# A change to a kernel

A Trainium2 kernel in raw Bass. Each change is traced through the code before it is run; then its result is given, and at the end why.

## The inputs

The reference program's inputs, by name, type and shape:

~~~text
x: float32 [32, 128, 128]
ctx_1024: float32 [32, 77, 128]
L0_attn_Wq: float32 [1024, 128]
L0_attn_Wk: float32 [1024, 128]
L0_attn_Wv: float32 [1024, 128]
L0_attn_Wg: float32 [8, 128]
L0_attn_bg: float32 [8]
L0_attn_Wdl: float32 [96, 128]
L0_attn_Lparam: float32 [8, 12]
L0_attn_Wo: float32 [128, 1024]
L0_attn_ln_g: float32 [128]
L0_attn_ln_b: float32 [128]
L0_xattn_Wq: float32 [128, 128]
L0_xattn_bq: float32 [128]
L0_xattn_Wk: float32 [128, 128]
L0_xattn_bk: float32 [128]
L0_xattn_Wv: float32 [128, 128]
L0_xattn_bv: float32 [128]
L0_xattn_Wo: float32 [128, 128]
L0_xattn_bo: float32 [128]
L0_ffn_norm_weight: float32 [128]
L0_ffn_gate_w: float32 [8, 128]
L0_ffn_w1: float32 [8, 256, 128]
L0_ffn_b1: float32 [8, 256]
L0_ffn_w2: float32 [8, 128, 256]
L0_ffn_b2: float32 [8, 128]
L1_attn_Wqkv: float32 [384, 128]
L1_attn_Wout: float32 [128, 128]
L1_attn_Wpos: float32 [16, 4]
L1_attn_coeffs: float32 [4, 101]
L1_xattn_ln_gamma: float32 [128]
L1_xattn_ln_beta: float32 [128]
L1_xattn_w_q: float32 [128, 1024]
L1_xattn_w_kv: float32 [128, 2048]
L1_xattn_w_out: float32 [1024, 128]
L1_xattn_b_out: float32 [128]
L1_xattn_gate: float32 [1]
L1_ffn_router_w: float32 [16, 128]
L1_ffn_gate_up_proj: float32 [16, 128, 256]
L1_ffn_down_proj: float32 [16, 128, 128]
L1_ffn_shared_gate_w: float32 [512, 128]
L1_ffn_shared_up_w: float32 [512, 128]
L1_ffn_shared_down_w: float32 [128, 512]
~~~

## The kernel

This version passes the check below. Parts that the changes do not touch are left out, as marked.

~~~python
from collections import namedtuple
from contextlib import ExitStack
import numpy as np
import concourse.bass as bass
from concourse import mybir
F32 = mybir.dt.float32
BF16 = mybir.dt.bfloat16
U32 = mybir.dt.uint32
I32 = mybir.dt.int32
ALU = mybir.AluOpType
ACT = mybir.ActivationFunctionType
AX = mybir.AxisListType
P = 128
BATCH = 32
T = 128
D = 128
M = 77
G = 4
GROUPS = BATCH // G
GT = G * T
# ... lines 21 to 34 left out
        self.engine, self.semaphore, self.i, self.per_group, self.links = engine, semaphore, i, per_group, 0
# ... lines 36 to 56 left out
        self.bank = ctx.enter_context(nc.psum_tensor("bank", [P, 8, 512], F32))
# ... lines 58 to 77 left out
    def __init__(self, core, sbuf, name, eps=LN_EPS):
        self.core, self.nc, self.eps = core, core.nc, eps
# ... lines 80 to 133 left out
        self.core, self.loads, self.landed, self.count = core, [], {}, {}
# ... lines 135 to 148 left out
TB = P // LEVELS
NB = T // TB
SMALL = H1 + LEVELS * H1
HALF = NB // 2 * H1 * TB
PAIR = G * H1
# ... lines 154 to 165 left out
def decay_constants():
# ... lines 167 to 170 left out
    spread = np.broadcast_to(of_head[:, None, :, None], (PAIR, NB // 2, H1, TB)).reshape(PAIR, HALF)
# ... lines 172 to 189 left out
def stage1(nc, core, w, a, scratch, bias_dram, waits, following):
    with ExitStack() as local:
# ... lines 192 to 217 left out
        sums = sbuf("s1_sums", [P, T])
        stationary = sbuf("s1_chosen_rows", [P, 2, G, T])
        moving = sbuf("s1_spread_rows", [P, 2, HALF])
        decay = sbuf("s1_decay", [P, 2, HALF])
        weight = sbuf("s1_weight", [P, 2, HALF])
        aT = sbuf("s1_aT", [P, 2, H1, T])
        sem = core.plain_semaphore
# ... lines 225 to 261 left out
        x_ready = sem("s1_x_ready")
        filled = sem("s1_filled")
        drained = sem("s1_drained")
        bank = core.bank
        LEVEL, SCORE, OUT = 2, 4, 6
        waits.update(x_of=lambda engine, g: engine.wait_ge(x_ready, g + 1),
# ... lines 268 to 277 left out
        def take(*user):
            place[user] = len(place)
# ... lines 280 to 285 left out
        for step in range(FIRST, LAST):
# ... lines 287 to 297 left out
            if group_at(step, SOFT) is not None:
                take("sums", group_at(step, SOFT))
# ... lines 300 to 361 left out
        def _(pool):
# ... lines 363 to 381 left out
            def operands_of(g):
                pool.wait_ge(drained, place["sums", g] + 1)
# ... lines 384 to 388 left out
                for half in range(2):
                    rows = slice(2 * half * PAIR, (2 * half + 1) * PAIR)
                    t = slice(half * (T // 2), (half + 1) * (T // 2))
                    shape = [PAIR, NB // 2, H1, TB]
                    nc.gpsimd.tensor_tensor(
                        moving[rows, g % 2, :].rearrange("p (a h b) -> p a h b", h=H1, b=TB),
                        sums[rows, t].rearrange("p (a b) -> p a b", b=TB).unsqueeze(2).to_broadcast(shape),
                        w.s1_minus_head[rows, :].unsqueeze(1).unsqueeze(3).to_broadcast(shape),
                        ALU.mult).then_inc(operands_ready, 1)
                    pool.wait_ge(operands_ready, 4 * g + half + 1)
                for half in range(2):
                    rows = slice((2 * half + 1) * PAIR, (2 * half + 2) * PAIR)
                    nc.gpsimd.tensor_tensor(
                        stationary[rows, g % 2, :, :], sums[rows, :].unsqueeze(1).to_broadcast([PAIR, G, T]),
                        w.s1_of_batch[rows, :].unsqueeze(2).to_broadcast([PAIR, G, T]),
                        ALU.mult).then_inc(operands_ready, 1)
                    pool.wait_ge(operands_ready, 4 * g + half + 3)
# ... lines 406 to 412 left out
            def add_to_x(g):
# ... lines 414 to 421 left out
                nc.gpsimd.tensor_tensor(x, x, z[:, :, :], ALU.add).then_inc(x_ready, 1)
# ... lines 423 to 427 left out
            nc.gpsimd.affine_select(out=core.ident[:, :], in_=core.ident[:, :], compare_op=ALU.not_equal, fill=1.0, base=0,
# ... lines 429 to 445 left out
        def _(act):
# ... lines 447 to 492 left out
            def keep_sums(g):
                act.wait_ge(filled, place["sums", g] + 1)
                if g:
                    act.wait_ge(operands_ready, 4 * g)
                nc.scalar.copy(sums[:, :], bank[:, ring_bank("sums", g), 0:T]).then_inc(drained, 1)
# ... lines 498 to 544 left out
        def _(dve):
# ... lines 546 to 581 left out
            def soft_of(g):
                dve.wait_ge(log_ready, g + 1)
                if g:
                    dve.wait_ge(filled, place["sums", g - 1] + 1)
# ... lines 586 to 627 left out
            def z_of(g):
                dve.wait_ge(rstd2_ready, g + 1)
                if g:
                    dve.wait_ge(x_ready, g)
# ... lines 632 to 662 left out
        def _(pe):
            def fill(*user):
                if place[user] >= len(RINGED):
                    pe.wait_ge(drained, place[user] - len(RINGED) + 1)
                return ring_bank(*user)
# ... lines 668 to 674 left out
            def flip_xn(g):
                into = fill("xnT", g)
# ... lines 677 to 683 left out
            def small_of(g):
                into = fill("small", g)
# ... lines 686 to 692 left out
            def sums_of(g):
                into = fill("sums", g)
                pe.wait_ge(rates_ready, g + 1)
                nc.tensor.matmul(bank[:, into, 0:T], rates[:, :, :].rearrange("p r c -> p (r c)"), w.upto[:, :], start=True, stop=True).then_inc(filled, 1)
            def query_of(b, c):
                into = fill("q", b, c)
# ... lines 699 to 703 left out
            def value_of(b, c):
                into = fill("v", b, c)
# ... lines 706 to 708 left out
            def logdecay_of(b):
                g, n = b // G, b % G
                pe.wait_ge(operands_ready, 4 * (g + 1))
                into = [fill("decay", b, j) for j in range(2)]
                for j in range(2):
                    rows = slice(2 * j * PAIR, 2 * (j + 1) * PAIR)
                    nc.tensor.matmul(bank[:, into[j], :], stationary[rows, g % 2, n, :], moving[rows, g % 2, :],
# ... lines 716 to 745 left out
            def filters():
                into = fill("filtered", 0)
# ... lines 748 to 750 left out
            def head_bias():
                into = fill("by_head", 0)
# ... lines 753 to 755 left out
            def flip_bias(k):
                into = fill("bias", k)
                pe.wait_ge(bias_landed, 32)
                half, first = k // 2, 4 * (k % 2)
                nc.tensor.matmul(bank[:, into, :], w.flip[:, :],
                                 reversed_bias[half][:, first:first + 4, :].rearrange("p h t -> p (h t)"), start=True,
# ... lines 762 to 798 left out
H = 16
# ... lines 800 to 805 left out
    def __init__(self, core, sbuf, name, keys, bias=None, shares=False):
        self.core, self.nc, self.keys, self.bias, self.shares = core, core.nc, keys, bias, shares
# ... lines 808 to 885 left out
LANE = P // LANES
# ... lines 887 to 901 left out
def narrow_attention(nc, core, w, s, t, before, stack, ctxT_dram=None, bias=None):
# ... lines 903 to 907 left out
    def folded(weight, first, columns):
        return weight[:, :, :].rearrange("p h d -> p (h d)")[:, first:first + columns]
# ... lines 910 to 928 left out
    sem = core.plain_semaphore
# ... lines 930 to 955 left out
    x_ready = sem(s + "_x_ready")
    bank = core.bank
# ... lines 958 to 961 left out
    def take(*user):
        place[user] = len(place)
# ... lines 964 to 1163 left out
    def by_vector(dve, piece, following=None):
# ... lines 1165 to 1216 left out
        def add_to_x(b):
# ... lines 1218 to 1221 left out
            nc.vector.tensor_tensor(x, bank[:, WORK, OUT], x, ALU.add).then_inc(x_ready, 1)
# ... lines 1223 to 1258 left out
    def by_tensor(pe, piece, following=None):
        def fill(*user):
            if place[user] >= len(FLIPS):
                pe.wait_ge(drained, place[user] - len(FLIPS) + 1)
            return flip_bank(*user)
        def fold_bias():
            into = fill("bias", 0)
            pe.wait_ge(bv_ready, 1)
            nc.tensor.matmul(bank[:, into, 0:D], bv_wide[:, :], t["o"][:, :], start=True, stop=True).then_inc(filled, 1)
        def flip_xn(g):
            into = fill("xn", g)
# ... lines 1270 to 1273 left out
        def project_k(g):
            into = fill("k", g)
# ... lines 1276 to 1281 left out
        def project_q(g):
            into = fill("q", g)
# ... lines 1284 to 1286 left out
        def project_v(g):
            into = fill("v", g)
# ... lines 1289 to 1292 left out
        def scores_of(b):
# ... lines 1294 to 1299 left out
            for r in range(LANES):
                rows = slice(LANE * r, LANE * (r + 1))
                last = nc.tensor.matmul(bank[:, SCORE + r, 0:LANES * keys],
                                        qT[rows, b % G * T:(b % G + 1) * T],
                                        own[rows, b % 2, :, :].rearrange("p j m -> p (j m)"), start=True,
                                        stop=True, tile_position=(LANE * r, 0))
            last.then_inc(scored, 1)
        def flip_p(b, part):
            pe.wait_ge(exp_ready, 2 * b + part + 1)
            for q in (2 * part, 2 * part + 1):
                into = fill("p", b, q)
# ... lines 1311 to 1314 left out
        def weigh(b):
            pe.wait_ge(drained, max(place["p", b, 3], place["v", b // G]) + 1)
            pe.wait_ge(ones_ready, 1)
            if b:
                pe.wait_ge(x_ready, b)
# ... lines 1320 to 1330 left out
        def output_of(b):
            pe.wait_ge(o_ready, b + 1)
            if b:
                pe.wait_ge(x_ready, b)
# ... lines 1335 to 1415 left out
    after = After(x_of=lambda engine, g: engine.wait_ge(x_ready, G * (g + 1)),
                  memory=lambda engine: engine.wait_ge(x_ready, BATCH), score_banks=None, work_bank=None,
# ... lines 1418 to 1440 left out
FLIGHTS = 4
# ... lines 1442 to 1454 left out
def stage3(nc, core, w, a, sorted_dram, done_dram, regions_cleared, before, stack):
# ... lines 1456 to 1482 left out
    sums = sbuf("sums", [P, E3])
    running = sbuf("running", [P, SORTED + 1, E3], BF16)
    earlier = sbuf("earlier", [P, P], BF16)
# ... lines 1486 to 1494 left out
    rows = tokens[:, 0:FLIGHTS, :, :].rearrange("p f n d -> p (f n) d")
# ... lines 1496 to 1498 left out
    def sem(name):
        return core.ctx.enter_context(nc.semaphore("s3_" + name))
# ... lines 1501 to 1528 left out
    gathered = [sem(f"gathered{k}") for k in range(2)]
# ... lines 1530 to 1533 left out
    x_ready = sem("x_ready")
    added = sem("added")
    bank = core.bank
# ... lines 1537 to 1540 left out
    def take(*user):
        turn[user] = len(turn)
# ... lines 1543 to 1551 left out
    take("rows", 0)
    take("rows", 1)
    for q in range(QUADS3):
        if q + 2 < QUADS3:
            take("rows", q + 2)
# ... lines 1557 to 1587 left out
    def by_sync(sp):
# ... lines 1589 to 1591 left out
        def load(q):
            for n in range(q * G, (q + 1) * G, 2):
                pair = nc.sync.value_load(pairs_index[0:1, n // 2:n // 2 + 1], min_val=0, max_val=ALL_ROWS ** 2 - 1)
                for k, tile in enumerate((pair & (ALL_ROWS - 1), pair >> ALL_ROWS.bit_length() - 1)):
                    sp.dma_start(rows[:, (n + k) % (FLIGHTS * G), :],
# ... lines 1597 to 1602 left out
        for q in range(QUADS3):
            if q + FLIGHTS < QUADS3:
                sp.wait_ge(filled, turn["rows", q] + 1)
# ... lines 1606 to 1611 left out
    def by_gpsimd(pool, piece, following=None):
# ... lines 1613 to 1641 left out
        def add_total(g):
# ... lines 1643 to 1645 left out
            nc.gpsimd.tensor_tensor(x, x, total[:, g % 2, :, :], ALU.add).then_inc(x_ready, 1)
# ... lines 1647 to 1677 left out
    def gather(pool, step):
# ... lines 1679 to 1688 left out
        for k in range(2):
            nc.gpsimd.indirect_dma_start(
                out=rows[:, j % 2 * 2 * G + 2 * n + k, :], out_offset=None, in_=done_dram[:, :],
                in_offset=bass.IndirectOffsetOnAxis(ap=done_index[:, b, k:k + 1], axis=0)).then_inc(gathered[j % 2], 16)
    def add_results(dve, g):
        j = g - DENSE
        dve.wait_ge(gathered[j % 2], (j // 2 + 1) * G * 2 * 16)
        dve.wait_ge(x_normed, GROUPS)
        for k in range(2):
            if k:
                dve.wait_ge(added, 2 * j + 1)
            for n in range(G):
                x = core.x[:, g * G + n, :]
                last = nc.vector.scalar_tensor_tensor(
                    out=x, in0=rows[:, j % 2 * 2 * G + 2 * n + k, :], scalar=share[:, g * G + n, k:k + 1], in1=x,
# ... lines 1704 to 1706 left out
    def by_scalar(act, piece, following=None):
# ... lines 1708 to 1749 left out
        def keep_offset(g):
            act.wait_ge(filled, turn["offset", g] + 1)
            if g >= 2:
                act.wait_ge(x_ready, g - 1)
# ... lines 1754 to 1768 left out
        def keep_rows(q):
            act.wait_ge(filled, turn["rows", q] + 1)
            if q >= 2:
                act.wait_ge(hidden_done, CHUNKS * UNITS3 + q - 1)
            nc.scalar.activation(rowsT[:, q % 2, :], bank[:, turn_bank("rows", q), :], ACT.Copy,
# ... lines 1774 to 1826 left out
    def by_vector(dve, piece, following=None):
# ... lines 1828 to 1839 left out
        def route(g):
# ... lines 1841 to 1860 left out
            if g >= DENSE:
# ... lines 1862 to 1864 left out
                link(nc.vector.tensor_reduce(sums[:, :], chosen[:, tens, :].rearrange("p n e -> p e n"), AX.X, ALU.add))
                if j == 0:
                    dve.wait_ge(constants_ready, 1)
                nc.vector.tensor_tensor(running[:, j + 1, :], running[:, j, :], sums[:, :],
# ... lines 1869 to 2000 left out
    def by_tensor(pe, piece, following=None):
        def fill(*user):
            if turn[user] >= 2:
                pe.wait_ge(drained, turn[user] - 1)
            return turn_bank(*user)
        def flip_tokens(g):
            into = fill("xnT", g)
# ... lines 2008 to 2011 left out
        def logits_of(g):
            into = fill("logits", g)
# ... lines 2014 to 2018 left out
        def flip_combine(g):
            into = fill("ahead or combine", g)
# ... lines 2021 to 2025 left out
        def count_ahead(g):
            into, j = fill("ahead or combine", g), g - DENSE
# ... lines 2028 to 2038 left out
        def count_all():
            into = fill("counts", 0)
# ... lines 2041 to 2043 left out
        def offset_of(g):
            into = fill("offset", g)
# ... lines 2046 to 2072 left out
        def flip_rows(q):
            into = fill("rows", q)
            pe.wait_ge(rows_landed[q % FLIGHTS], (q // FLIGHTS + 1) * G * 16)
            for n in range(G):
                last = nc.tensor.transpose(bank[:, into, n * T:(n + 1) * T], rows[:, (q * G + n) % (FLIGHTS * G), :],
# ... lines 2078 to 2082 left out
        def hidden_of_tiles(q, owned):
            pe.wait_ge(drained, turn["rows", q] + 1)
# ... lines 2085 to 2092 left out
        def flip_hidden(q):
            pe.wait_ge(gelu_ready, q + 1)
            for c in range(CHUNKS):
                into = fill("hidden", q, c)
# ... lines 2097 to 2196 left out
    def x_of(engine, g):
        if g < DENSE:
            engine.wait_ge(x_ready, g + 1)
# ... lines 2200 to 2202 left out
    after = After(x_of=x_of, memory=lambda engine: engine.wait_ge(core.set_back, 1),
                  score_banks=lambda pe: pe.wait_ge(biased, QUADS3),
                  work_bank=lambda pe: pe.wait_ge(out_used, LAST), gather=gather)
# ... lines 2206 to 2212 left out
    before = row[None, :] - np.arange(TAPS)[:, None]
# ... lines 2214 to 2227 left out
class Ring:
# ... lines 2229 to 2232 left out
    def take(self, *user):
        self.place[user] = len(self.place)
    def bank(self, *user):
        return RING + self.place[user] % RINGS
    def fill(self, pe, *user):
        if self.place[user] >= RINGS:
            pe.wait_ge(self.drained, self.place[user] - RINGS + 1)
        return self.bank(*user)
# ... lines 2241 to 2253 left out
def stage5(nc, core, w, ctxT_dram, route, x_from):
    with ExitStack() as local:
# ... lines 2256 to 2276 left out
        sem = core.plain_semaphore
# ... lines 2278 to 2301 left out
        x_ready = sem("s5_x_ready")
        bank = core.bank
        ring = route.ring
        take, ring_bank, place, filled, drained = ring.take, ring.bank, ring.place, ring.filled, ring.drained
# ... lines 2306 to 2438 left out
        def _(dve):
# ... lines 2440 to 2488 left out
            def add_to_x(b):
# ... lines 2490 to 2492 left out
                nc.vector.tensor_tensor(x, bank[:, OUT, 0:D], x, ALU.add).then_inc(x_ready, 1)
                if b % G == G - 1:
                    dve.wait_ge(x_ready, b + 1)
# ... lines 2496 to 2528 left out
        def _(pe):
# ... lines 2530 to 2532 left out
            def fold(k, left, right, folded):
                for pair in range(H // 4):
                    for e in range(2):
                        c, rows = H // 4 * k + pair, slice(DH5 * e, DH5 * (e + 1))
                        last = nc.tensor.matmul(fold_bank(2 * k + e)[:, pair, :], left[rows, c % PAIRS, :],
                                                right[rows, c % PAIRS, :], start=True, stop=True,
# ... lines 2539 to 2541 left out
            def flip_xn(g):
                into = ring.fill(pe, "xn", g)
# ... lines 2544 to 2547 left out
            def key_of(g, h):
                into = ring.fill(pe, "k", g, h)
# ... lines 2550 to 2554 left out
            def values_of(b, q):
                into, g = ring.fill(pe, "v", b, q), b // G
# ... lines 2557 to 2575 left out
            def flip_p(b, q):
                pe.wait_ge(share_ready, 2 * b + q // 2 + 1)
                into = ring.fill(pe, "p", b, q)
# ... lines 2579 to 2583 left out
            def weigh(b):
                pe.wait_ge(drained, max(place["p", b, QUAD - 1], place["v", b, QUAD - 1]) + 1)
                if b:
                    pe.wait_ge(x_ready, b)
                for j in range(TILES5):
                    last = nc.tensor.matmul(bank[:, OUT, 0:D], pT[:, b % 2, j, :],
                                            values(b, j // PER_QUAD)[:, j % PER_QUAD, :], start=(j == 0),
                                            stop=(j == TILES5 - 1))
                last.then_inc(weighed, 1)
            for k in range(2):
                fold(k, w.s5_wkT, w.s5_wqT, keys_folded)
            pe.wait_ge(wo_scaled, 1)
            for k in range(2, 4):
                fold(k, w.s5_wvT, w.s5_wo, values_folded)
            pe.wait_ge(kq_ready, FOLDS)
            for h in range(H):
                key_of(0, h)
            flip_xn(0)
            for step in range(BATCH + 2):
                if step < BATCH:
                    scores_of(step)
                if step >= 2:
                    weigh(step - 2)
                if 1 <= step <= BATCH:
                    for q in range(QUAD):
                        values_of(step - 1, q)
                for q in range(QUAD):
                    if 1 <= step <= BATCH:
                        flip_p(step - 1, q)
                    if heads_in(step):
                        key_of(step // G + 1, heads_in(step)[q])
                if step % G == G - 1 and step // G + 1 < GROUPS:
                    flip_xn(step // G + 1)
                route.by_tensor(pe, step)
        def x_to(engine):
            engine.wait_ge(x_ready, BATCH)
# ... lines 2620 to 2626 stand in the diff
def stage6_weights(w, a):
    w.s6_routerT = w.load("s6", "w_s6_routerT", [P, E6], a["s6_routerT"])
    w.s6_count = w.load("s6", "w_s6_count", [P, E6], a["count"].unsqueeze(0).to_broadcast([P, E6]))
    w.s6_gateup = w.load("s6", "w_s6_gateup", [P, E6, EXP6], a["s6_gateup"].rearrange("e d f -> d e f"))
    w.s6_down = w.load("s6", "w_s6_down", [P, E6, D], a["s6_down"].rearrange("e f d -> f e d"))
    w.s6_sgateT = w.load("s6", "w_s6_sgateT", [P, SHARED * P], a["s6_sgateT"])
    w.s6_supT = w.load("s6", "w_s6_supT", [P, SHARED * P], a["s6_supT"])
    w.s6_sdownT = w.load("s6", "w_s6_sdownT", [P, SHARED, D], a["s6_sdownT"].rearrange("(c p) d -> p c d", p=P))
    w.earlier = w.load("s6", "w_earlier", [P, P], a["earlier"])
    w.tile_start = w.load("s6", "w_tile_start", [1, TILES6], a["tile_start"].unsqueeze(0))
    w.owner_digit = w.load("s6", "w_owner_digit", [1, TILES6], a["owner_digit"].unsqueeze(0))
    w.row_digit = w.load("s6", "w_row_digit", [1, TILES6], a["row_digit"].unsqueeze(0))
class Routing:
    def __init__(self, core, w, stack, sorted_dram, regions_cleared):
        self.core, self.nc, self.w, self.sorted_dram = core, core.nc, w, sorted_dram
        self.regions_cleared = regions_cleared
        def sbuf(name, shape, dtype=F32):
            return stack.enter_context(core.nc.sbuf_tensor("s6_" + name, shape, dtype))
        def sem(name):
            return core.plain_semaphore("s6_" + name)
        self.ring = Ring(core)
        self.stats = sbuf("stats", [P, G, 6])
        self.moments = sbuf("moments", [P, 2, G, 2])
        self.variance = sbuf("variance", [P, G])
        self.rstd = sbuf("rstd", [P, 2, G])
        self.logits = sbuf("logits", [P, G, E6])
        self.best = sbuf("best", [P, 2, G, 8])
        self.where = sbuf("where", [P, G, 8], U32)
        self.index = sbuf("index", [P, BATCH])
        self.score = sbuf("score", [P, G])
        self.chosen = sbuf("chosen", [P, BATCH, E6], BF16)
        self.sums = sbuf("sums", [P, E6])
# ... lines 2659 to 2661 left out
        self.earlier = sbuf("earlier", [P, P], BF16)
        self.before = sbuf("before", [P, BATCH, E6])
# ... lines 2664 to 2711 left out
    def by_vector(self, dve, step):
        nc, w = self.nc, self.w
        for g, k in self.phases(step):
# ... lines 2715 to 2734 left out
            if k == 4:
# ... lines 2736 to 2754 left out
                nc.vector.tensor_reduce(self.sums[:, :], self.chosen[:, batches, :].rearrange("p n e -> p e n"), AX.X,
# ... lines 2756 to 2759 left out
                nc.vector.tensor_tensor(self.running[:, g + 1, :], self.running[:, g, :], self.sums[:, :],
# ... lines 2761 to 2807 left out
        nc, bank, ring = self.nc, self.core.bank, self.ring
# ... lines 2809 to 2828 left out
    def by_tensor(self, pe, step):
        nc, bank, ring = self.nc, self.core.bank, self.ring
        for g, k in self.phases(step):
            if k == 2:
                into = ring.fill(pe, "xnT", g)
# ... lines 2834 to 2838 left out
            if k == 3:
                into = ring.fill(pe, "logits", g)
# ... lines 2841 to 2845 left out
            if k == 5:
                into = ring.fill(pe, "before", g)
# ... lines 2848 to 2860 left out
def stage6(nc, core, w, route, out, sorted_dram, done_dram, x_from):
    with ExitStack() as local:
        def sbuf(name, shape, dtype=F32):
            return local.enter_context(nc.sbuf_tensor(name, shape, dtype))
        silu = sbuf("s6_silu", [P, 2, GT])
        shared = sbuf("s6_shared", [P, RECENT, GT])
        hidden = sbuf("s6_hidden", [P, 2, GT])
        hiddenT = sbuf("s6_hiddenT", [P, 2, GT])
        rowsT = sbuf("s6_rowsT", [P, 2, GT])
        routed = sbuf("s6_routed", [P, 2, G, D])
        rows = sbuf("s6_rows", [P, TILES6, D])
        padded = sbuf("s6_padded", [P, 2, E6], I32)
        ends = sbuf("s6_ends", [P, E6])
        starts = sbuf("s6_starts", [P, E6])
        gap = sbuf("s6_gap", [1, E6])
        place = sbuf("s6_place", [P, BATCH, E6])
        done = sbuf("s6_done", [P, BATCH])
        done_index = sbuf("s6_done_index", [P, BATCH], U32)
        passed = sbuf("s6_passed", [1, TILES6, E6 - 1])
        skipped = sbuf("s6_skipped", [1, TILES6, E6 - 1])
        owner = sbuf("s6_owner", [1, 2, TILES6])
        owners = sbuf("s6_owners", [1, 2, QUADS6, G])
        owners_index = sbuf("s6_owners_index", [1, QUADS6], I32)
        pairs = sbuf("s6_pairs", [1, 2, TILES6 // 2, 2])
        pairs_index = sbuf("s6_pairs_index", [1, TILES6 // 2], I32)
        sem = core.plain_semaphore
        gateup_done = sem("s6_gateup_done")
        silu_ready = sem("s6_silu_ready")
        hidden_ready = sem("s6_hidden_ready")
        down_done = sem("s6_down_done")
        x_ready = sem("s6_x_ready")
        settled = sem("s6_settled")
        owners_ready = sem("s6_owners_ready")
        first_rows_ready = sem("s6_first_rows_ready")
# ... lines 2895 to 2901 stand in the diff
        GATE, SUM = 0, 7
        LOADED = 6
# ... lines 2904 to 2911 stand in the diff
        def unit(chunk):
            return chunk if chunk < FIRST_SHARED else chunk + QUADS6
        def expert_unit(q):
            return FIRST_SHARED + q
        for step in range(BATCH + 2, LAST):
            route.take_turns(step)
        ring.take("total", 0)
        ring.take("rows", 0)
        ring.take("rows", 1)
        for q in range(QUADS6):
            if q + 2 < QUADS6:
                ring.take("rows", q + 2)
            if q:
# ... lines 2925 to 2930 stand in the diff
        block = core.block
        @block.sync
        def _(sp):
            x_from(sp)
            def load(q):
                for n in range(q * G, (q + 1) * G, 2):
                    pair = nc.sync.value_load(pairs_index[0:1, n // 2:n // 2 + 1], min_val=0, max_val=ALL_ROWS ** 2 - 1)
                    for k, tile in enumerate((pair & (ALL_ROWS - 1), pair >> ALL_ROWS.bit_length() - 1)):
                        sp.dma_start(rows[:, n + k, :], tiles_dram[bass.ds(tile & (ALL_ROWS - 1), 1), :, :].rearrange(
                            "k p d -> p (k d)")).then_inc(rows_landed[q], 16)
            sp.wait_ge(first_rows_ready, 1)
            for k in range(2):
                sp.wait_ge(route.dispatched[k], GROUPS // 2 * G * 16)
            for q in range(LOADED):
                load(q)
            for q in range(QUADS6):
                sp.wait_ge(ring.drained, ring.place["routed", q] + 1)
                sp.dma_start(done_dram[q * GT:(q + 1) * GT, :].rearrange("(n p) d -> p n d", p=P),
# ... lines 2949 to 2959 stand in the diff
            for step in range(BATCH + 2, LAST):
                route.by_gpsimd(pool, step)
            pool.wait_ge(done_ready, 1)
# ... lines 2963 to 2974 stand in the diff
            def silu_of(u):
                act.wait_ge(gateup_done, u + 1)
                if u >= 2:
                    act.wait_ge(hidden_ready, u - 1)
                nc.scalar.activation(silu[:, u % 2, :], bank[:, GATE + 2 * (u % 2), :],
                                     ACT.Silu).then_inc(silu_ready, 1)
            def keep_rows(q):
                act.wait_ge(ring.filled, ring.place["rows", q] + 1)
                if q >= 2:
                    act.wait_ge(gateup_done, expert_unit(q - 2) + 1)
                nc.scalar.copy(rowsT[:, q % 2, :], bank[:, ring.bank("rows", q), :]).then_inc(ring.drained, 1)
            def expert_silu(q):
                u = expert_unit(q)
                act.wait_ge(gateup_done, u + 1)
                if u >= 2:
                    act.wait_ge(hidden_ready, u - 1)
                nc.scalar.activation(silu[:, u % 2, :].rearrange("p (n f) -> p n f", f=P), gate_and_up(u)[:, :, 0:P],
                                     ACT.Silu).then_inc(silu_ready, 1)
            def keep_hidden(q):
                act.wait_ge(ring.filled, ring.place["hidden", q] + 1)
                if q >= 2:
                    act.wait_ge(ring.filled, ring.place["routed", q - 2] + 1)
                nc.scalar.copy(hiddenT[:, q % 2, :], bank[:, ring.bank("hidden", q), :]).then_inc(ring.drained, 1)
            def keep_routed(q):
                act.wait_ge(ring.filled, ring.place["routed", q] + 1)
                if q >= 2:
                    act.wait_ge(routed_stored[q % 2], 16 * (q // 2))
                nc.scalar.copy(routed[:, q % 2, :, :].rearrange("p n d -> p (n d)"),
                               bank[:, ring.bank("routed", q), :]).then_inc(ring.drained, 1)
            nc.scalar.preload_act_table_set("silu_and_others")
            for step in range(BATCH + 2, LAST):
                for s in units_in(step):
                    silu_of(unit(s))
                route.by_scalar(act, step)
            keep_rows(0)
            keep_rows(1)
            expert_silu(0)
            for q in range(QUADS6):
                if q + 1 < QUADS6:
                    expert_silu(q + 1)
                if q + 2 < QUADS6:
                    keep_rows(q + 2)
# ... lines 3017 to 3024 stand in the diff
            x_from(dve)
            def shared_of(s):
                dve.wait_ge(silu_ready, unit(s) + 1)
                if s >= RECENT:
                    dve.wait_ge(down_done, (s - RECENT) // SHARED + 1)
                nc.vector.tensor_tensor(shared[:, s % RECENT, :], bank[:, GATE + 2 * (unit(s) % 2) + 1, :],
                                        silu[:, unit(s) % 2, :], ALU.mult).then_inc(hidden_ready, 1)
            def add_shared(i):
                dve.wait_ge(down_done, i + 1)
                x = core.x[:, i * G:(i + 1) * G, :]
                nc.vector.tensor_tensor(x, bank[:, SUM, :].rearrange("p (n d) -> p n d", d=D), x,
# ... lines 3036 to 3042 stand in the diff
                nc.vector.tensor_scalar(padded[:, 0, :], bank[:, ring.bank("total", 0), 0:E6], float(P - 1), None,
                                        ALU.add).then_inc(ring.drained, 1)
                dve.wait_ge(ring.drained, ring.place["total", 0] + 1)
                nc.vector.tensor_scalar(padded[:, 1, :], padded[:, 0, :], 7, 7, ALU.logical_shift_right,
                                        ALU.logical_shift_left).then_inc(settled, 1)
                dve.wait_ge(settled, 1)
                nc.vector.tensor_tensor_scan(ends[:, :], padded[:, 1, :], route.no_rows[:, :], 0.0, ALU.add,
                                             ALU.add)
                nc.vector.tensor_scalar(gap[:, :], padded[0:1, 1, :], -1.0, float(REGION), ALU.mult,
                                        ALU.add).then_inc(settled, 1)
                dve.wait_ge(settled, 2)
                tile_start = w.tile_start[:, :].unsqueeze(2).to_broadcast([1, TILES6, E6 - 1])
                nc.vector.tensor_tensor(passed[:, :, :],
                                        ends[0:1, 0:E6 - 1].unsqueeze(1).to_broadcast([1, TILES6, E6 - 1]), tile_start,
                                        ALU.is_le).then_inc(settled, 1)
                dve.wait_ge(settled, 3)
                nc.vector.tensor_tensor(skipped[:, :, :], passed[:, :, :],
                                        gap[:, 0:E6 - 1].unsqueeze(1).to_broadcast([1, TILES6, E6 - 1]),
                                        ALU.mult).then_inc(settled, 1)
                dve.wait_ge(settled, 4)
                nc.vector.tensor_reduce(owner[:, 1, :], skipped[:, :, :], AX.X, ALU.add).then_inc(settled, 1)
                dve.wait_ge(settled, 5)
                nc.vector.tensor_tensor(owner[:, 1, :], owner[:, 1, :], w.tile_start[:, :],
                                        ALU.add).then_inc(settled, 1)
                dve.wait_ge(settled, 6)
                nc.vector.tensor_scalar(owner[:, 1, :], owner[:, 1, :], float(E6 * REGION - P), None,
                                        ALU.min).then_inc(settled, 1)
                dve.wait_ge(settled, 7)
                nc.vector.tensor_tensor(pairs[:, 0, :, :].rearrange("p k n -> p (k n)"), owner[:, 1, :],
                                        w.row_digit[:, :], ALU.mult).then_inc(settled, 1)
                dve.wait_ge(settled, 8)
                nc.vector.tensor_tensor(pairs[:, 1, :, 0], pairs[:, 0, :, 0], pairs[:, 0, :, 1],
                                        ALU.add).then_inc(settled, 1)
                dve.wait_ge(settled, 9)
                nc.vector.tensor_copy(pairs_index[:, :], pairs[:, 1, :, 0]).then_inc(first_rows_ready, 1)
                nc.vector.tensor_reduce(owner[:, 0, :], passed[:, :, :], AX.X, ALU.add).then_inc(settled, 1)
                dve.wait_ge(settled, 10)
                nc.vector.tensor_tensor(owners[:, 0, :, :].rearrange("p k n -> p (k n)"), owner[:, 0, :],
                                        w.owner_digit[:, :], ALU.mult).then_inc(settled, 1)
                dve.wait_ge(settled, 11)
                nc.vector.tensor_reduce(owners[:, 1, :, 0], owners[:, 0, :, :], AX.X, ALU.add).then_inc(settled, 1)
                dve.wait_ge(settled, 12)
                nc.vector.tensor_copy(owners_index[:, :], owners[:, 1, :, 0]).then_inc(owners_ready, 1)
            def done_places():
                nc.vector.tensor_tensor(starts[:, :], ends[:, :], padded[:, 1, :], ALU.subtract).then_inc(settled, 1)
                dve.wait_ge(settled, 13)
                nc.vector.tensor_tensor(place[:, :, :], route.chosen[:, :, :],
                                        starts[:, :].unsqueeze(1).to_broadcast([P, BATCH, E6]),
                                        ALU.mult).then_inc(settled, 1)
                dve.wait_ge(settled, 14)
                nc.vector.tensor_reduce(done[:, :], place[:, :, :], AX.X, ALU.add).then_inc(settled, 1)
                dve.wait_ge(settled, 15)
                nc.vector.tensor_tensor(done[:, :], done[:, :], route.rank[:, :], ALU.add).then_inc(settled, 1)
                dve.wait_ge(settled, 16)
                nc.vector.tensor_copy(done_index[:, :], done[:, :]).then_inc(done_ready, 1)
            def expert_hidden(q):
                u = expert_unit(q)
                dve.wait_ge(silu_ready, u + 1)
                if q >= 2:
                    dve.wait_ge(ring.filled, ring.place["hidden", q - 2] + 1)
                by_tile = "p (n f) -> p n f"
# ... lines 3104 to 3113 stand in the diff
                    settle()
                for s in units_in(step):
                    shared_turn(s)
            done_places()
            for q in range(QUADS6):
                expert_hidden(q)
            for s in range(FIRST_SHARED, GROUPS * SHARED):
                shared_turn(s)
# ... lines 3122 to 3130 stand in the diff
            def total():
                into = ring.fill(pe, "total", 0)
                nc.tensor.matmul(bank[:, into, 0:E6], route.ones[:, :], route.running[:, GROUPS, :], start=True,
                                 stop=True).then_inc(ring.filled, 1)
            def shared_hidden(s):
                i, c, u = s // SHARED, s % SHARED, unit(s)
                pe.wait_ge(ring.drained, ring.place["xnT", i] + 1)
                if u >= 2:
                    pe.wait_ge(hidden_ready, u - 1)
                gate = GATE + 2 * (u % 2)
                nc.tensor.matmul(bank[:, gate, :], w.s6_sgateT[:, c * P:(c + 1) * P], route.xnT(i), start=True,
                                 stop=True)
                nc.tensor.matmul(bank[:, gate + 1, :], w.s6_supT[:, c * P:(c + 1) * P], route.xnT(i), start=True,
                                 stop=True).then_inc(gateup_done, 1)
            def shared_down(i):
                pe.wait_ge(hidden_ready, unit(SHARED * i + SHARED - 1) + 1)
                if i:
                    pe.wait_ge(x_ready, i)
                for n in range(G):
                    for c in range(SHARED):
                        last = nc.tensor.matmul(bank[:, SUM, n * D:(n + 1) * D],
# ... lines 3152 to 3160 stand in the diff
                pe.wait_ge(rows_landed[q], G * 16)
                for n in range(G):
                    last = nc.tensor.transpose(bank[:, into, n * T:(n + 1) * T], rows[:, q * G + n, :],
                                               core.ident[:, :])
                last.then_inc(ring.filled, 1)
            def owners_of(q):
                digits = nc.tensor.value_load(owners_index[0:1, q:q + 1], min_val=0, max_val=E6 ** G - 1)
                return [(digits >> 4 * n) & (E6 - 1) for n in range(G)]
            def expert_gateup(q, owners):
                u = expert_unit(q)
                pe.wait_ge(ring.drained, ring.place["rows", q] + 1)
                if u >= 2:
                    pe.wait_ge(hidden_ready, u - 1)
                for n in range(G):
                    last = nc.tensor.matmul(gate_and_up(u)[:, n, :], rowsT[:, q % 2, n * T:(n + 1) * T],
                                            w.s6_gateup[:, bass.ds(owners[n], 1), :], start=True, stop=True)
                last.then_inc(gateup_done, 1)
            def expert_flip(q):
                into = ring.fill(pe, "hidden", q)
                pe.wait_ge(hidden_ready, expert_unit(q) + 1)
                for n in range(G):
                    last = nc.tensor.transpose(bank[:, into, n * T:(n + 1) * T],
                                               hidden[:, q % 2, n * P:(n + 1) * P], core.ident[:, :])
                last.then_inc(ring.filled, 1)
            def expert_down(q, owners):
                into = ring.fill(pe, "routed", q)
                pe.wait_ge(ring.drained, ring.place["hidden", q] + 1)
                for n in range(G):
                    last = nc.tensor.matmul(bank[:, into, n * D:(n + 1) * D], hiddenT[:, q % 2, n * T:(n + 1) * T],
                                            w.s6_down[:, bass.ds(owners[n], 1), :], start=True, stop=True)
                last.then_inc(ring.filled, 1)
            for step in range(BATCH + 2, LAST):
                for s in units_in(step):
                    shared_chunk(s)
                route.by_tensor(pe, step)
                if step == BATCH + 7:
                    total()
            pe.wait_ge(owners_ready, 1)
            expert_rows(0)
            expert_rows(1)
            now = owners_of(0)
            expert_gateup(0, now)
            for q in range(QUADS6):
                if q + 1 < QUADS6:
                    later = owners_of(q + 1)
                    expert_gateup(q + 1, later)
                if q + 2 < QUADS6:
                    expert_rows(q + 2)
                if q:
# ... lines 3210 to 3219 stand in the diff
    out = {"x": f["x"], "band": band, "upto": upto, "own": own}
    out["s1_stationary"], out["s1_moving"], out["s1_of_batch"], out["s1_minus_head"] = decay_constants()
    out["s1_wq"], out["s1_wk"], out["s1_wv"] = f["L0_attn_Wq"], f["L0_attn_Wk"], f["L0_attn_Wv"]
    out["s1_woT"] = f["L0_attn_Wo"].T
    levels = f["L0_attn_Wdl"].reshape(H1, -1, D)[:, :LEVELS].transpose(1, 0, 2).reshape(LEVELS * H1, D)
    out["s1_small"] = np.concatenate([f["L0_attn_Wg"], levels]).T
    out["s1_bias"] = np.concatenate([f["L0_attn_bg"], f["L0_attn_Lparam"][:, :LEVELS].T.reshape(-1)])
    out["s1_g"], out["s1_b"] = f["L0_attn_ln_g"], f["L0_attn_ln_b"]
    out["flip"] = np.eye(P, dtype=np.float32)[::-1]
    out["ctxT"] = f["ctx_1024"].reshape(BATCH * M, D).T
    out["lane_of"] = narrow_constants()
    for name in ("q", "k", "v", "o"):
        out[f"s2_w{name}T"] = f[f"L0_xattn_W{name}"].T
        out[f"s2_b{name}"] = f[f"L0_xattn_b{name}"]
    out["s3_norm"], out["s3_gateT"] = f["L0_ffn_norm_weight"], f["L0_ffn_gate_w"].T
    out["s3_w1T"] = f["L0_ffn_w1"].reshape(E3 * HID, D).T
    out["s3_b1T"] = f["L0_ffn_b1"].reshape(E3 * CHUNKS, P).T
    out["s3_w2T"] = f["L0_ffn_w2"].transpose(0, 2, 1).reshape(E3 * HID, D)
    out["s3_b2"], out["s3_b1"] = f["L0_ffn_b2"], f["L0_ffn_b1"].reshape(-1)
    out["count"] = np.arange(16, dtype=np.float32)
    out["earlier"] = np.triu(np.ones((P, P), np.float32), 1)
    out["tile_start"] = P * np.arange(TILES6, dtype=np.float32)
    out["owner_digit"] = (float(E6) ** (np.arange(TILES6) % G)).astype(np.float32)
    out["row_digit"] = (float(E6 * REGION // P) ** (np.arange(TILES6) % 2) / P).astype(np.float32)
    for k, name in enumerate(("q", "k", "v")):
        out[f"s4_w{name}T"] = f["L1_attn_Wqkv"][k * D:(k + 1) * D].T
    out["s4_woT"] = f["L1_attn_Wout"].T
    out["ramp"], out["s4_coeffsT"], out["s4_wposT"] = ramp_constants(), f["L1_attn_coeffs"].T, f["L1_attn_Wpos"].T
    out["s5_gamma"], out["s5_beta"] = f["L1_xattn_ln_gamma"], f["L1_xattn_ln_beta"]
    out["s5_wqT"], out["s5_wo"] = f["L1_xattn_w_q"].T, f["L1_xattn_w_out"]
# ... lines 3250 to 3253 left out
    out["s6_supT"], out["s6_sdownT"] = f["L1_ffn_shared_up_w"].T, f["L1_ffn_shared_down_w"].T
# ... lines 3255 to 3261 left out
        core = Core(nc, ctx)
# ... lines 3263 to 3306 left out
~~~

## The check

Each version is built for the chip and then run in the instruction-level simulator with its race detector on. The run must end, and the outputs must be finite and agree with the reference within bounds. A version can fail by a data race, a semaphore race, a deadlock, NaN or inf, wrong values, a read of memory that it has not written, or a refusal by the build. The simulator fills memory that was never written with NaN and refuses most reads of bytes that still belong to an earlier tile.

## Change 1, to the kernel above

~~~diff
--- before.py
+++ after.py
@@ -2620,7 +2620,7 @@
         return x_to
 SHARED = 4
 EXP6 = 2 * P
-RECENT = 6
+RECENT = 2 * SHARED
 QUADS6 = TILES6 // G
 PHASES = 11
 LAG = G + 2
@@ -2895,7 +2895,7 @@
         done_ready = sem("s6_done_ready")
         rows_landed = [sem(f"s6_rows_landed{q}") for q in range(QUADS6)]
         routed_stored = [sem(f"s6_routed_stored{k}") for k in range(2)]
-        gathered = sem("s6_gathered")
+        gathered = [sem(f"s6_gathered{k}") for k in range(2)]
         summed = sem("s6_summed")
         out_landed = sem("s6_out_landed")
         bank, ring = core.bank, route.ring
@@ -2904,8 +2904,9 @@
         ALL_ROWS = E6 * REGION // P
         tiles_dram = sorted_dram.rearrange("(k p) d -> k p d", p=P)
         LAST = (GROUPS - 1) * G + LAG + PHASES
-        UNITS = {BATCH + 3: 3, BATCH + 5: 1, BATCH + 7: 1, BATCH + 8: 7}
+        UNITS = {BATCH + 3: 2, BATCH + 5: 2, BATCH + 7: 2, BATCH + 8: 6}
         FIRST_SHARED = sum(UNITS.values())
+        LAST_CHUNKS = (GROUPS - 1) * SHARED
         def units_in(step):
             first = sum(n for s, n in UNITS.items() if s < step)
             return range(first, first + UNITS.get(step, 0))
@@ -2925,6 +2926,11 @@
                 ring.take("routed", q - 1)
             ring.take("hidden", q)
         ring.take("routed", QUADS6 - 1)
+        ring.take("last sum", 0)
+        ring.take("last sum", 1)
+        HALF = G // 2
+        def by_tokens(columns):
+            return columns.rearrange("p (n d) -> p n d", d=D)
         def gate_and_up(u):
             pair = GATE + 2 * (u % 2)
             return bank[:, pair:pair + 2, :].rearrange("p k (n f) -> p (k n) f", f=EXP6)
@@ -2949,11 +2955,16 @@
                              routed[:, q % 2, :, :]).then_inc(routed_stored[q % 2], 16)
                 if q + LOADED < QUADS6:
                     load(q + LOADED)
-            for i in range(GROUPS):
+            for i in range(GROUPS - 1):
                 sp.wait_ge(summed, i + 1)
                 sp.dma_start(out.rearrange("n t d -> t n d")[:, i * G:(i + 1) * G, :],
                              core.x[:, i * G:(i + 1) * G, :]).then_inc(out_landed, 16)
-            sp.wait_ge(out_landed, GROUPS * 16)
+            for k in range(2):
+                n = (GROUPS - 1) * G + k * HALF
+                sp.wait_ge(summed, GROUPS + k)
+                sp.dma_start(out.rearrange("n t d -> t n d")[:, n:n + HALF, :],
+                             core.x[:, n:n + HALF, :]).then_inc(out_landed, 16)
+            sp.wait_ge(out_landed, (GROUPS + 1) * 16)
         @block.gpsimd
         def _(pool):
             x_from(pool)
@@ -2963,12 +2974,13 @@
             for k in range(2):
                 pool.wait_ge(routed_stored[k], QUADS6 // 2 * 16)
             for n in range(BATCH):
-                if n and n % G == 0:
-                    pool.wait_ge(gathered, n * 16)
+                i = n // G
+                if n % G == 0 and i >= 2:
+                    pool.wait_ge(gathered[i % 2], i // 2 * G * 16)
                 nc.gpsimd.indirect_dma_start(
                     out=rows[:, n, :], out_offset=None, in_=done_dram[:, :],
                     in_offset=bass.IndirectOffsetOnAxis(ap=done_index[:, n:n + 1], axis=0)
-                    ).then_inc(gathered, 16)
+                    ).then_inc(gathered[i % 2], 16)
         @block.scalar
         def _(act):
             x_from(act)
@@ -3017,8 +3029,10 @@
                 if q:
                     keep_routed(q - 1)
                 keep_hidden(q)
+                if q >= QUADS6 - 2:
+                    silu_of(unit(FIRST_SHARED + q - (QUADS6 - 2)))
             keep_routed(QUADS6 - 1)
-            for s in range(FIRST_SHARED, GROUPS * SHARED):
+            for s in range(FIRST_SHARED + 2, GROUPS * SHARED):
                 silu_of(unit(s))
         @block.vector
         def _(dve):
@@ -3036,7 +3050,7 @@
                                         ALU.add).then_inc(x_ready, 1)
             def shared_turn(s):
                 shared_of(s)
-                if s % SHARED == 2 and s >= SHARED:
+                if s % SHARED == 2 and SHARED <= s < LAST_CHUNKS:
                     add_shared(s // SHARED - 1)
             def settle():
                 dve.wait_ge(ring.filled, ring.place["total", 0] + 1)
@@ -3104,10 +3118,21 @@
                 nc.vector.tensor_tensor(hidden[:, q % 2, :].rearrange(by_tile, f=P), gate_and_up(u)[:, :, P:EXP6],
                                         silu[:, u % 2, :].rearrange(by_tile, f=P), ALU.mult).then_inc(hidden_ready, 1)
             def add_routed(i):
-                dve.wait_ge(gathered, (i + 1) * G * 16)
+                dve.wait_ge(gathered[i % 2], (i // 2 + 1) * G * 16)
                 dve.wait_ge(x_ready, i + 1)
                 x = core.x[:, i * G:(i + 1) * G, :]
                 nc.vector.tensor_tensor(x, x, rows[:, i * G:(i + 1) * G, :], ALU.add).then_inc(summed, 1)
+            def add_last_group():
+                i = GROUPS - 1
+                dve.wait_ge(gathered[i % 2], (i // 2 + 1) * G * 16)
+                x = core.x[:, i * G:(i + 1) * G, :]
+                nc.vector.tensor_tensor(x, x, rows[:, i * G:(i + 1) * G, :], ALU.add).then_inc(x_ready, 1)
+                dve.wait_ge(x_ready, GROUPS)
+                for k in range(2):
+                    dve.wait_ge(down_done, GROUPS + k)
+                    half = core.x[:, i * G + k * HALF:i * G + (k + 1) * HALF, :]
+                    nc.vector.tensor_tensor(half, by_tokens(bank[:, ring.bank("last sum", k), 0:HALF * D]), half,
+                                            ALU.add).then_inc(summed, 1)
             for step in range(BATCH + 2, LAST):
                 route.by_vector(dve, step)
                 if step == BATCH + 8:
@@ -3122,9 +3147,9 @@
                 if s % SHARED == 3 and s // SHARED >= 5:
                     add_routed(2 * (s // SHARED) - 10)
                     add_routed(2 * (s // SHARED) - 9)
+            add_shared(GROUPS - 2)
             add_routed(GROUPS - 2)
-            add_shared(GROUPS - 1)
-            add_routed(GROUPS - 1)
+            add_last_group()
         @block.tensor
         def _(pe):
             x_from(pe)
@@ -3152,9 +3177,21 @@
                                                 shared[:, (SHARED * i + c) % RECENT, n * T:(n + 1) * T],
                                                 w.s6_sdownT[:, c, :], start=(c == 0), stop=(c == SHARED - 1))
                 last.then_inc(down_done, 1)
+            def last_down():
+                i = GROUPS - 1
+                pe.wait_ge(hidden_ready, unit(SHARED * i + SHARED - 1) + 1)
+                for n in range(G):
+                    if n % HALF == 0:
+                        into = ring.fill(pe, "last sum", n // HALF)
+                    for c in range(SHARED):
+                        last = nc.tensor.matmul(bank[:, into, n % HALF * D:(n % HALF + 1) * D],
+                                                shared[:, (SHARED * i + c) % RECENT, n * T:(n + 1) * T],
+                                                w.s6_sdownT[:, c, :], start=(c == 0), stop=(c == SHARED - 1))
+                    if n % HALF == HALF - 1:
+                        last.then_inc(down_done, 1)
             def shared_chunk(s):
                 shared_hidden(s)
-                if s % SHARED == 1 and s >= SHARED:
+                if s % SHARED == 1 and SHARED <= s < LAST_CHUNKS:
                     shared_down(s // SHARED - 1)
             def expert_rows(q):
                 into = ring.fill(pe, "rows", q)
@@ -3210,10 +3247,14 @@
                     expert_down(q - 1, before)
                 expert_flip(q)
                 before, now = now, later
+                if q >= QUADS6 - 2:
+                    shared_hidden(FIRST_SHARED + q - (QUADS6 - 2))
             expert_down(QUADS6 - 1, before)
-            for s in range(FIRST_SHARED, GROUPS * SHARED):
+            shared_down(FIRST_SHARED // SHARED - 1)
+            for s in range(FIRST_SHARED + 2, GROUPS * SHARED):
                 shared_chunk(s)
-            shared_down(GROUPS - 1)
+            shared_down(GROUPS - 2)
+            last_down()
 def laid_out(inputs):
     f = {k: np.asarray(v) for k, v in inputs.items()}
     band, upto, own = level_constants()
~~~

### Trace

1. The hunks, in order.
- `RECENT` goes 6 → 8, so `shared` becomes [P, 8, 512].
- `gathered` becomes two semaphores.
- `UNITS` becomes 2, 2, 2, 6, so `FIRST_SHARED` stays 12. `LAST_CHUNKS` = 28.
- Two ring turns "last sum" are added, with `HALF` = 2 and `by_tokens`.
- Sync stores the last group in two halves; `out_landed` goes to 144.
- Pool alternates `gathered[i % 2]`.
- Scalar moves silu of chunks 12 and 13 into the last two expert trips.
- `shared_turn` stops calling `add_shared` at s ≥ 28.
- `add_routed` waits on `gathered[i % 2]`; `add_last_group` is new.
- The vector tail becomes `add_shared(6)`, `add_routed(6)`, `add_last_group()`.
- `last_down` is new; in `shared_chunk` the call of `shared_down` is limited to s < 28.
- Tensor moves `shared_hidden(12)` and `(13)` into the expert loop; the tail gains `shared_down(2)`, `shared_down(6)`, `last_down()`.

2. Unit numbering. Write Q for `QUADS6`; its value is left out. Units 0..11 are early chunks, 12..11+Q are experts, and chunk s ≥ 12 is unit s+Q. `gateup_done`, `silu_ready` and `hidden_ready` are counters, so each must rise in unit order.
- Tensor, trip Q-2: `expert_gateup(Q-1)` is unit 11+Q, then `shared_hidden(12)` is unit 12+Q. Trip Q-1 has no gate-up and issues unit 13+Q.
- Scalar has the same order: `expert_silu(Q-1)`, then `silu_of` for 12+Q, then 13+Q.
- Vector is unchanged: all `expert_hidden`, then chunks 12 onward.

All three counters stay in unit order.

3. Can the interleave deadlock?
- `shared_hidden(12)` waits `hidden_ready` ≥ 11+Q, which is `expert_hidden(Q-2)`. `expert_flip(Q-2)` just waited for the same value.
- Scalar `silu_of(12+Q)` waits `gateup_done` ≥ 13+Q from that `shared_hidden(12)`, issued right after `expert_flip(Q-2)`, which `keep_hidden(Q-2)` needed anyway.
- Trip Q-1: `expert_down(Q-2)` needs `keep_hidden(Q-2)`, which precedes the new silu. `expert_flip(Q-1)` needs `expert_hidden(Q-1)`, which needs `expert_silu(Q-1)`, also earlier.
- `shared_hidden(13)` waits 12+Q, already met by that flip.
- `expert_down(Q-1)` needs `keep_hidden(Q-1)`, which stands before `silu_of(13+Q)`. `keep_routed(Q-1)` follows that silu, whose producer precedes `expert_down(Q-1)` on Tensor.
- Vector `shared_of(12)` waits `down_done` ≥ (12-8)//4+1 = 2, given by `shared_down(1)` at s = 9.

No cycle forms.

4. Gate banks and `silu` slots. Unit 12+Q reuses the bank pair of unit 10+Q. `pe.wait_ge(hidden_ready, u - 1)` orders it after the vector read, and that read followed `silu_ready` for the scalar read. `silu_of` holds the same wait before it overwrites `silu[:, u % 2, :]`. Both reuses are guarded by those lines.

5. `shared` slots with 8. Chunk s overwrites chunk s-8, which `shared_down((s-8)//4)` reads. The wait is (s-8)//4+1: 1 at s = 8, 3 at s = 16, 6 at s = 28 and s = 31. `down_done` rises in order: i = 0 at s = 5, 1 at s = 9, 2 explicitly (s = 13 no longer passes through `shared_chunk`), 3 at 17, 4 at 21, 5 at 25, 6 in the tail, then `last_down` gives 8 and 9. Group 6 sits in slots 0..3 (24..27 mod 8) and group 7 in 4..7, so the late `shared_down(6)` reads chunks that nothing overwrote. The growth is 2 × 2048 = 4096 bytes per partition; the SBUF total cannot be formed from the printed lines.

6. The SUM bank handshake.
- `shared_down(2)` waits `hidden_ready` ≥ 12 and `x_ready` ≥ 2; `add_shared(1)` runs at s = 10.
- Vector at s = 14 runs `shared_of(14)`, then `add_shared(2)` waiting 3. Tensor issues `shared_down(2)` before `shared_hidden(14)`.
- `shared_down(3)` at s = 17 needs `x_ready` ≥ 3 and chunk 15, both earlier on Vector.
- `shared_down(5)` at s = 25 needs `add_shared(4)` from s = 22; `add_shared(5)` runs at s = 26.
- `shared_down(6)` needs `x_ready` ≥ 6 and comes after `shared_hidden(31)`. Vector's `add_shared(6)` comes after `shared_of(31)` and `add_routed(4)`, `(5)`; none of those needs `down_done` above 6.

Every write of bank 7 follows the add that read it.

7. Early steps with new `UNITS`. Chunks 0,1 run at step 35, 2,3 at 37, 4,5 at 39 and 6..11 at 40; before it was 0..2, 3, 4 and 5..11. `shared_hidden` waits for `ring.place["xnT", i]`. Chunk 5 moves to step 39 but belongs to group 1, as does chunk 4, which already ran there. `shared_down(0)` now runs at step 39, needs `hidden_ready` ≥ 4 from step 37 and writes bank 7 one step sooner. Tensor then runs `route.by_tensor` and `total()`. Vector at step 40 runs `settle()` before chunk 6, and `total()` depends on nothing from step 40. Tensor's chunk 8 waits for Vector's chunk 6, which follows `settle()`, so this resolves. `phases`, `RING` and `RINGS` are left out.

8. Gather semaphores. The Trainium skill, "DMA: Bandwidth & Descriptors", states that DMAs in flight on one semaphore can fill each other's count.
- Group i adds 4 × 16 = 64 to `gathered[i % 2]`.
- Pool before group 2 waits `gathered[0]` ≥ 64, before group 3 `gathered[1]` ≥ 64, before group 7 `gathered[1]` ≥ 192. Each is the full count issued so far on that semaphore.
- Vector waits 64 for i = 0 and 1, 256 on `gathered[0]` for i = 6, and 256 on `gathered[1]` for i = 7.

Group i+2 is issued only after group i has fully landed, so reaching 64·(i//2+1) always means group i is complete. The gathers write disjoint rows of `rows`, after the unchanged `routed_stored` waits.

9. "last sum" ring turns. Let N be the number of turns before them. `ring.fill` waits `drained` ≥ N-RINGS+1 and N-RINGS+2; all N earlier turns drain, so both are reachable. For RINGS ≥ 2 these free exactly the previous users of the two banks, which differ. `last_down` raises `down_done`, not `ring.filled`, and no later turn exists, so the missing ring increments are never awaited. Each token tile runs c = 0..3 to completion before the next `start=True` in that bank. The Trainium skill, "PSUM — Partial Sum Buffer", states that such a matmul clears bits and not data, so columns 0:128 survive. The same page states that matmuls complete in program order, so one increment per half suffices. Vector reads the first bank while Tensor writes the second, without collision.

10. The vector tail. `x_ready` counts `add_shared(0..6)` = 7. `add_routed(4)` and `(5)` wait 5 and 6, both met; `add_routed(6)` waits 7 directly after `add_shared(6)`. `add_last_group` adds rows 28..31 and raises `x_ready` to 8, and `dve.wait_ge(x_ready, GROUPS)` orders the read after that write. The halves wait `down_done` ≥ 8 and 9. Shapes are [P, 2, 128] on both sides, with one PSUM input. Group 7 receives routed then shared, the same sum in another order.

11. Sync. `summed` counts 1..7 from `add_routed(0..6)`, then 8 and 9. Sync waits 1..7, then 8 for tokens 28:30 and 9 for 30:32. The first half-store does not overlap the second half-add. Nine stores give 144, equal to `(GROUPS + 1) * 16`.

12. Weighing. No fault follows from the printed lines. The riskiest new access is the write into the "last sum" ring banks with their vector read, closed by `ring.fill` and `dve.wait_ge(down_done, GROUPS + k)`. Next is the pair of gather groups in flight, closed by `pool.wait_ge(gathered[i % 2], i // 2 * G * 16)`. The open points are the 4096 extra SBUF bytes and the unprinted routing phases. The version is expected to pass.

Verdict before the run: it passes the check (chance of passing: 85 in 100).

### Result

The version passed the check. It also gave the right result on a Trainium2 chip.

## Why change 1 passed

A near version failed with a data race:

~~~text
PsumBankConflict: PSUM bank conflict (core 0): DVE READ(bank) and the earlier PE WRITE(bank) both use PSUM bank 4, partitions 0-31, and nothing orders them: the earlier instruction is PE instruction #8362 and engine DVE is only synchronized with PE instructions through #8354.
Prior Instruction I-26511 :  PE Matmult out=[dt.float32@bank_set+2432:[[4096, 128], [1, 128]]] in=[dt.float32@w_s6_sdownT_set+384:[[512, 128], [1, 128]], dt.float32@s6_shared_set+3968:[[4096, 128], [1, 128]]] start_tensor_calc=False stop_tensor_calc=True tile_size=(128, 128) tile_position=(0, 0)  update:S[s6_down_done]++1
[cut]
~~~

From that version to this one:

~~~diff
--- before.py
+++ after.py
@@ -2928,4 +2928,5 @@
         ring.take("routed", QUADS6 - 1)
         ring.take("last sum", 0)
+        ring.take("last sum", 1)
         HALF = G // 2
         def by_tokens(columns):
@@ -3128,9 +3129,8 @@
                 nc.vector.tensor_tensor(x, x, rows[:, i * G:(i + 1) * G, :], ALU.add).then_inc(x_ready, 1)
                 dve.wait_ge(x_ready, GROUPS)
-                sums = by_tokens(bank[:, ring.bank("last sum", 0), :])
                 for k in range(2):
                     dve.wait_ge(down_done, GROUPS + k)
                     half = core.x[:, i * G + k * HALF:i * G + (k + 1) * HALF, :]
-                    nc.vector.tensor_tensor(half, sums[:, k * HALF:(k + 1) * HALF, :], half,
+                    nc.vector.tensor_tensor(half, by_tokens(bank[:, ring.bank("last sum", k), 0:HALF * D]), half,
                                             ALU.add).then_inc(summed, 1)
             for step in range(BATCH + 2, LAST):
@@ -3180,9 +3180,10 @@
             def last_down():
                 i = GROUPS - 1
-                into = ring.fill(pe, "last sum", 0)
                 pe.wait_ge(hidden_ready, unit(SHARED * i + SHARED - 1) + 1)
                 for n in range(G):
+                    if n % HALF == 0:
+                        into = ring.fill(pe, "last sum", n // HALF)
                     for c in range(SHARED):
-                        last = nc.tensor.matmul(bank[:, into, n * D:(n + 1) * D],
+                        last = nc.tensor.matmul(bank[:, into, n % HALF * D:(n % HALF + 1) * D],
                                                 shared[:, (SHARED * i + c) % RECENT, n * T:(n + 1) * T],
                                                 w.s6_sdownT[:, c, :], start=(c == 0), stop=(c == SHARED - 1))
~~~

The most fragile place is the split of the last group's sum into two halves. In `last_down` the line `if n % HALF == HALF - 1:` raises `down_done` to 8 after tile n = 1, and Vector starts its first add at `dve.wait_ge(down_done, GROUPS + k)` while Tensor still writes tiles 2 and 3.

The near version held all four tiles in one bank, `bank[:, into, n * D:(n + 1) * D]`. The write in the message starts at element 2432 = 4 × 512 + 3 × 128, bank 4, tile n = 3, with `w_s6_sdownT_set+384` (c = 3) and the `down_done` increment. Vector was synchronized only through #8354, eight matmuls (2 tiles × 4 chunks) before #8362, at the matmul that raises `down_done` to 8. The reader's line is cut from the message, but the only Vector instruction between the waits for 8 and 9 is the k = 0 add, which reads columns 0:256. The columns were disjoint.

The rule comes from the message and the Trainium skill, "PSUM — Partial Sum Buffer": two engines on one bank and quadrant at the same time collide whatever the columns, and the run ends with status 1004.

Here `ring.take("last sum", 1)` and `into = ring.fill(pe, "last sum", n // HALF)` give each half its own ring bank, and Vector reads `ring.bank("last sum", k)` only after that bank's last matmul.

The trace in hindsight. Step 9 decided it: "Vector reads the first bank while Tensor writes the second, without collision", and step 12 named that access as the riskiest. 

Step 9 rested on the unprinted `RINGS` (assumed at least 2) and on every earlier ring turn draining; step 2 kept `QUADS6`, whose value is unprinted, as Q; step 7 rested on the left-out `phases` and on bank 7 being free of earlier users at step 39. The build settles the 4096 extra SBUF bytes of step 5. The pass settles, for the checker, the two distinct banks and the earlier `shared_down(0)`; the chip run gave the right result as well.

To carry over. When a change lets Vector read part of a PSUM result while Tensor still writes the rest, check that the two parts sit in different banks (or quadrants), since disjoint columns of one bank still collide; match each semaphore count to the last matmul into the bank being read.
